# Layer norm, causal linear attention, residual, then an int8-quantised feed-forward layer

A Trainium2 kernel in raw Bass, and a series of changes to it. Each change is traced through the code, then its result is given.

The kernel runs in two phases over 64 tiles of 128 rows (batch 8, length 1024, width 512). The first phase normalises x, projects it, runs chunked causal linear attention with a running state, adds the residual, spills the result to `x1_spill` and keeps four statistics per row. The second phase derives one global quantisation scale from those statistics, then streams each tile through scale and shift (ACT), rounding (DVE), transpose and matmul (PE), scaling back and the residual add (DVE). Buffers are rings indexed by tile number, and every engine has its own instruction stream. Hand-placed semaphores order them: `upto(i, t)` is 8i + t + 1 in the second phase, so a wait on it means that the named stage has finished that tile.

## The inputs

The reference program's inputs, by name, type and shape:

~~~text
L0_attn_x: float32 [8, 1024, 512]
L0_attn_qkv_w: float32 [1536, 512]
L0_attn_qkv_b: float32 [1536]
L0_attn_out_w: float32 [512, 512]
L0_attn_out_b: float32 [512]
L0_ffn_weight_int8: int8 [512, 512]
L0_ffn_weight_scale: float32 [512, 1]
L0_ffn_bias: float32 [512]
~~~

## The kernel

This version passes the check below. Parts that the changes do not touch are left out, as marked.

~~~python
from contextlib import ExitStack
import numpy as np
import concourse.bass as bass
from concourse import mybir
ALU = mybir.AluOpType
ACT = mybir.ActivationFunctionType
AX = mybir.AxisListType
F32 = mybir.dt.float32
F32R = mybir.dt.float32r
BF16 = mybir.dt.bfloat16
I8 = mybir.dt.int8
I32 = mybir.dt.int32
P = 128
LN_EPS = 1e-05
FEATURE_EPS = 1e-06
DEN_EPS = 1e-06
SCALE_EPS = 1e-05
INT8_MAX = 127.0
ROUND_MAGIC = 12582912.0
def build(nc, x, qkv_wt, qk_b, v_b, out_wt, out_b, ffn_wt, ffn_scale, ffn_bias, out):
    B, L, E = x.shape
    HEADS = 16
    D = E // HEADS
    EC = E // P
    CHUNK = P
    CB = L // CHUNK
    GROUP = 2
    GT = GROUP * CHUNK
    N = B * CB
    HG = HEADS // 4
    QK = 2 * HG
    VW = D + 1
    HB = HEADS // 2
    AHEAD = 2 * GROUP
    LN_STEPS = 5
    x_t = x.rearrange("b (c p) e -> (b c) p e", p=P)
    out_t = out.rearrange("b (c p) e -> (b c) p e", p=P)
    x1_spill = nc.dram_tensor("x1_spill", (N, P, E), F32, kind="Internal").ap()
    def tile_of(dram, n):
        return dram[n] if isinstance(n, int) else dram[bass.ds(n, 1)].rearrange("a p e -> (a p) e")
    with ExitStack() as top:
        def sem(name):
            return top.enter_context(nc.semaphore(name))
        def buf(stack, name, shape, dt=F32):
            return stack.enter_context(nc.sbuf_tensor(name, shape, dt))
        ident = buf(top, "ident", [P, P])
        ident_bf = buf(top, "ident_bf", [P, P], BF16)
        all_stats = buf(top, "all_stats", [P, B, CB, 4])
        ffn_i8 = buf(top, "ffn_i8", [P, EC, E // 4], I32)
        ffn_w = buf(top, "ffn_w", [P, EC, E], BF16)
        dq_row = buf(top, "dq_row", [P, E])
        fb_row = buf(top, "fb_row", [P, E])
        w_loaded = [sem(f"w_loaded{i}") for i in range(2)]
        consts_loaded = [sem(f"const_loaded{i}") for i in range(6)]
        pool_consts = sem("pool_consts")
        bias_ready = sem("bias_ready")
        w_hi_done = sem("w_hi_done")
        w_lo_done = sem("w_lo_done")
# ... lines 59 to 95 left out
        def upto(b, c, per=1, k=None):
            return (b * CB + c) * per + (per if k is None else k)
        def upto_inner(b, c, per=1, k=None):
            return (b * (CB - 1) + c) * per + (per if k is None else k)
        def batches(eng, body):
            body(0, True, False)
            with eng.Fori(1, B - 1) as b:
                body(b, False, False)
            body(B - 1, False, True)
        with ExitStack() as one:
# ... lines 106 to 140 left out
            def bank(name, shape):
                return one.enter_context(nc.psum_tensor(name, shape, F32))
# ... lines 143 to 147 left out
            UNITS = [[("xt", 0)] + [("qk", i) for i in range(6)],
# ... lines 149 to 154 left out
            def _(sp):
                def load_x(c):
                    sp.dma_start(xs[:, c, :], x_t[c]).then_inc(x_loaded[c], 16)
                load_x(0)
                load_x(1)
                for i in range(EC):
                    if i >= 2:
                        sp.wait_ge(w_lo_done, i - 1)
                    sp.dma_start(stage[:, i % 2, :], qkv_wt[i * P:(i + 1) * P, :]).then_inc(w_loaded[i % 2], 16)
                for c in range(2, CB):
                    load_x(c)
                for h in range(2):
                    sp.wait_ge(w_lo_done, EC - 1 + h)
                    sp.dma_start(stage[:, h, 0:2 * E].rearrange("p (c n) -> p c n", c=2),
                                 out_wt[2 * h * P:2 * (h + 1) * P, :].rearrange("(c p) n -> p c n", p=P)
                                 ).then_inc(w_loaded[h], 16)
                def store_x1(b, c):
                    sp.wait_ge(x1_ready, upto(b, c))
                    sp.dma_start(tile_of(x1_spill, b * CB + c), xs[:, c % CB, :]).then_inc(x1_stored[c % CB], 16)
                def body(b, first, last):
                    for c in range(CB):
                        if first and c == 0:
                            continue
                        store_x1(b, c - 1)
                        if last and c > 0:
                            continue
                        p = (c - 1) % CB
                        sp.wait_ge(x1_stored[p], (b if c == 0 else b + 1) * 16)
                        sp.wait_ge(x1_read, upto(b, c - 1))
                        sp.dma_start(xs[:, p, :], tile_of(x_t, b * CB + (c - 1 + CB))).then_inc(x_loaded[p], 16)
                batches(sp, body)
                store_x1(B - 1, CB - 1)
                for c in range(CB):
                    sp.wait_ge(x1_stored[c], 16 * B)
            @block.gpsimd
            def _(pool):
                pool.memset(ident[:, :], 0.0).then_inc(pool_consts, 1)
                pool.memset(state[:, :, :, :], 0.0).then_inc(pool_consts, 1)
                pool.memset(v1[:, :, :, :, :], 1.0).then_inc(pool_consts, 1)
                pool.wait_ge(pool_consts, 3)
                pool.affine_select(out=ident[:, :], in_=ident[:, :], compare_op=ALU.not_equal, fill=1.0,
                                   base=0, pattern=[[-1, P]], channel_multiplier=1).then_inc(pool_consts, 1)
                def add_bias(b, c):
                    pool.wait_ge(xn_ready, upto(b, c))
                    pool.tensor_tensor(xs[:, c % CB, :], xs[:, c % CB, :], o_bias[:, :], ALU.add).then_inc(xb_ready, 1)
                pool.wait_ge(consts_loaded[2], 16)
                for c in range(AHEAD):
                    add_bias(0, c)
                def body(b, first, last):
                    for c in range(CB):
                        for r in range(4):
                            pool.wait_ge(sc_copied, upto(b, c, 4, r + 1))
                            pool.nop(nofuse=True)
                            pool.affine_select(out=am[:, r, :, :], in_=am[:, r, :, :], compare_op=ALU.is_ge,
                                               fill=0.0, base=0, pattern=[[0, HG], [1, CHUNK]],
                                               channel_multiplier=-1).then_inc(masked, 1)
                            if r == 1 and not (last and c >= CB - AHEAD):
                                add_bias(b, c + AHEAD)
                batches(pool, body)
            @block.tensor
            def _(pe):
                last_user = [None, None]
                def take_bank(b, kind, c, i):
                    n = unit_bank[(kind, c % GROUP if kind == "xt" else i)]
                    if last_user[n]:
                        was, wc, wi = last_user[n]
                        if was == "xt":
                            pe.wait_ge(xt_lo_done, upto(b, wc))
                        elif was == "qk":
                            pe.wait_ge(qk_done, upto(b, wc, QK // GROUP, wi + 1))
                        else:
                            pe.wait_ge(v_done, upto(b, wc))
                    last_user[n] = (kind, c, i)
                    return unit[:, n, :]
                def transpose_x(b, c):
                    dst = take_bank(b, "xt", c, 0)
                    pe.wait_ge(xn_ready, upto(b, c))
                    for i in range(EC):
                        mm = pe.transpose(dst[:, i * P:(i + 1) * P], xn[:, c % GROUP, i * P:(i + 1) * P], ident[:, :])
                    mm.then_inc(xt_ready, 1)
                def project_qk(b, g, i):
                    f = ((i + HG) % QK) * P
                    dst = take_bank(b, "qk", GROUP * g, i)
                    if i == 0:
                        pe.wait_ge(xt_lo_done, upto(b, GROUP * g + 1))
                    terms = [(k, wp, xp) for k in range(EC) for wp, xp in ((w_hi, xt_hi), (w_hi, xt_lo), (w_lo, xt_hi))]
                    for n, (k, wp, xp) in enumerate(terms):
                        mm = pe.matmul(dst[:, 0:GT], wp[:, k, f:f + P], xp[:, g % 2, k, :],
                                       start=(n == 0), stop=(n == len(terms) - 1))
                    mm.then_inc(qk_ready, 1)
                def project_v(b, g, j):
                    dst = take_bank(b, "v", GROUP * g + j, j)
                    terms = [(k, wp, xp) for k in range(EC) for wp, xp in ((w_hi, xt_hi), (w_lo, xt_hi), (w_hi, xt_lo))]
                    for n, (k, wp, xp) in enumerate(terms):
                        mm = pe.matmul(dst, xp[:, g % 2, k, j * P:(j + 1) * P], wp[:, k, 2 * E:3 * E],
                                       start=(n == 0), stop=(n == len(terms) - 1))
                    mm.then_inc(v_ready, 1)
                def project(b, g, u):
                    (project_qk if u[0] == "qk" else project_v)(b, g, u[1])
                def place(c):
                    return (c // GROUP) % 2, slice(c % GROUP * P, (c % GROUP + 1) * P)
                def scores(b, c, r, first):
                    par, at = place(c)
                    if r == 0:
                        pe.wait_ge(qk_done, upto(b, c - c % GROUP, QK // GROUP, QK))
                    if not (first and c == 0 and r < 2):
                        pe.wait_ge(sc_copied, upto(b, c, 4, r - 1))
                    for g in range(HG):
                        mm = pe.matmul(sc[:, r % 2, g, :], k_t[D * r:D * (r + 1), par, g, at],
                                       q_t[D * r:D * (r + 1), par, g, at], start=True, stop=True)
                    mm.then_inc(sc_ready, 1)
                def transpose_attn(b, c):
                    pe.wait_ge(attn_ready, upto(b, c, 2))
                    if c % CB < CB - 1:
                        pe.wait_ge(kn_copied, upto_inner(b, c))
                    for i in range(EC):
                        mm = pe.transpose(misc[:, i * P:(i + 1) * P],
                                          attn[:, 4 * i:4 * i + 4, :].rearrange("p h d -> p (h d)"), ident[:, :])
                    mm.then_inc(at_ready, 1)
                def project_out(b, c):
                    pe.wait_ge(at_lo_done, upto(b, c))
                    terms = [(k, wp, xp) for k in range(EC) for wp, xp in ((wo_hi, at_hi), (wo_lo, at_hi), (wo_hi, at_lo))]
                    for n, (k, wp, xp) in enumerate(terms):
                        mm = pe.matmul(misc[:, :], xp[:, k, :], wp[:, k, :], start=(n == 0), stop=(n == len(terms) - 1))
                    mm.then_inc(op_ready, 1)
                def transpose_keys(b, c, first):
                    par, at = place(c)
                    if not (first and c == 0):
                        pe.wait_ge(x1_ready, upto(b, c - 1))
                    for g in range(HG):
                        mm = pe.transpose(misc[:, g * P:(g + 1) * P], k_t[:, par, g, at], ident[:, :])
                    mm.then_inc(kn_ready, 1)
# ... lines 287 to 329 left out
                def body(b, first, last):
                    if not first:
                        last_user[:] = [("v", j, j) for j in range(2)]
                    for c in range(CB):
                        g = c // GROUP + 1
                        todo = [] if last and g >= CB // GROUP else UNITS[c % GROUP][1:]
                        def projections(n):
                            for u in todo[:n]:
                                project(b, g, u)
                            del todo[:n]
                        todo = list(todo)
                        if not (last and c >= CB - AHEAD):
                            transpose_x(b, c + AHEAD)
                        scores(b, c, 0, first)
                        scores(b, c, 1, first)
                        if not (first and c == 0):
                            transpose_attn(b, c - 1)
                        projections(2)
                        scores(b, c, 2, first)
                        scores(b, c, 3, first)
                        if not (first and c == 0):
                            project_out(b, c - 1)
                        projections(1)
                        if c < CB - 1:
                            transpose_keys(b, c, first)
                        outputs(b, c, 0, first)
                        if c % GROUP == 0:
                            projections(1)
                        outputs(b, c, 1, first)
                        if c < CB - 1:
                            keys_values(b, c, 0, first)
                        projections(1)
                        if c < CB - 1:
                            keys_values(b, c, 1, first)
                        projections(len(todo))
# ... lines 365 to 368 left out
            def _(act):
# ... lines 370 to 377 left out
                def ln_root(b, g):
                    act.wait_ge(ln_var, b * (CB // GROUP) + g + 1)
                    act.activation(sq[:, :], ve[:, :], ACT.Sqrt).then_inc(ln_sqrt, 1)
                def split_x(b, c):
                    act.wait_ge(xt_ready, upto(b, c))
                    act.activation(xt_hi[:, (c // GROUP) % 2, :, c % GROUP * P:(c % GROUP + 1) * P],
                                   unit[:, unit_bank[("xt", c % GROUP)], :].rearrange("p (c n) -> p c n", c=EC),
                                   ACT.Copy).then_inc(xt_hi_done, 1)
                def copy_scores(b, c, r, first):
                    if r == 0 and not (first and c == 0):
                        act.wait_ge(o_ready, upto(b, c - 1, 2))
                    act.wait_ge(sc_ready, upto(b, c, 4, r + 1))
                    act.activation(am[:, r, :, :], sc[:, r % 2, :, :], ACT.Copy).then_inc(sc_copied, 1)
                def split_attn(b, c):
                    act.wait_ge(at_ready, upto(b, c))
                    act.activation(at_hi[:, :, :], misc[:, :].rearrange("p (c n) -> p c n", c=EC),
                                   ACT.Copy).then_inc(at_hi_done, 1)
                ln_root(0, 0)
                for c in range(GROUP):
                    split_x(0, c)
                for i in range(EC):
                    act.wait_ge(w_loaded[i % 2], 16 * (i // 2 + 1))
                    act.activation(w_hi[:, i, :], stage[:, i % 2, :], ACT.Copy).then_inc(w_hi_done, 1)
                ln_root(0, 1)
                for h in range(2):
                    act.wait_ge(w_loaded[h], 16 * (EC // 2 + 1))
                    act.activation(wo_hi[:, 2 * h:2 * h + 2, :], stage[:, h, 0:2 * E].rearrange("p (c n) -> p c n", c=2),
                                   ACT.Copy).then_inc(w_hi_done, 1)
                ln_root(0, 2)
                for c in range(GROUP, AHEAD):
                    split_x(0, c)
                act.wait_ge(consts_loaded[5], 16)
                act.activation(ffn_w[:, :, :], ffn_i8[:, :, :].bitcast(I8), ACT.Copy).then_inc(ffn_w_ready, 1)
                act.wait_ge(pool_consts, 4)
                act.activation(ident_bf[:, :], ident[:, :], ACT.Copy).then_inc(ffn_w_ready, 1)
                def body(b, first, last):
                    for c in range(CB):
                        if not (last and c >= CB - AHEAD):
                            split_x(b, c + AHEAD)
                        copy_scores(b, c, 0, first)
                        copy_scores(b, c, 1, first)
                        if not (first and c == 0):
                            split_attn(b, c - 1)
                        copy_scores(b, c, 2, first)
                        copy_scores(b, c, 3, first)
                        if c < CB - 1:
                            act.wait_ge(kn_ready, upto_inner(b, c))
                            act.activation(kn[:, :, :], misc[:, :].rearrange("p (g n) -> p g n", g=HG),
                                           ACT.Copy).then_inc(kn_copied, 1)
                        if c % GROUP == 1 and not (last and c // GROUP + 3 >= CB // GROUP):
                            ln_root(b, c // GROUP + 3)
                batches(act, body)
                split_attn(B - 1, CB - 1)
            @block.vector
            def _(dve):
                def ln_moments(b, g, first):
                    for j in range(GROUP):
                        c = GROUP * g + j
                        dve.wait_ge(x_loaded[c % CB], (b + c // CB + 1) * 16)
                        dve.bn_stats(stats[:, j, :], xs[:, c % CB, :]).then_inc(ln_stats, 1)
                    for j in range(GROUP):
                        dve.wait_ge(ln_stats, upto(b, GROUP * g + j))
                        dve.nop(nofuse=True)
                        dve.bn_aggr(mv[:, j, :], stats[:, j, :]).then_inc(ln_mv, 1)
                    dve.wait_ge(ln_mv, upto(b, GROUP * g + 1))
                    dve.tensor_scalar(ve[:, :], mv[:, :, 1], LN_EPS, None, ALU.add).then_inc(ln_var, 1)
                def ln_normalise(b, g):
                    n = b * (CB // GROUP) + g
                    dve.wait_ge(ln_sqrt, n + 1)
                    dve.reciprocal(r0[:, :], sq[:, :]).then_inc(ln_step, 1)
                    dve.wait_ge(ln_step, n * LN_STEPS + 1)
                    dve.tensor_tensor(t0[:, :], r0[:, :], r0[:, :], ALU.mult).then_inc(ln_step, 1)
                    dve.wait_ge(ln_step, n * LN_STEPS + 2)
                    dve.tensor_tensor(t1[:, :], t0[:, :], ve[:, :], ALU.mult).then_inc(ln_step, 1)
                    dve.wait_ge(ln_step, n * LN_STEPS + 3)
                    dve.tensor_scalar(t2[:, :], t1[:, :], -0.5, 1.5, ALU.mult, ALU.add).then_inc(ln_step, 1)
                    dve.wait_ge(ln_step, n * LN_STEPS + 4)
                    dve.tensor_tensor(rstd[:, :], r0[:, :], t2[:, :], ALU.mult).then_inc(ln_step, 1)
                    dve.wait_ge(ln_step, n * LN_STEPS + 5)
                    for j in range(GROUP):
# ... lines 458 to 460 left out
                        dve.tensor_scalar(xn[:, j, :], xs[:, c % CB, :], mv[:, j, 0:1], rstd[:, j:j + 1],
                                          ALU.subtract, ALU.mult).then_inc(xn_ready, 1)
                def split_x(b, c):
                    par, at = (c // GROUP) % 2, slice(c % GROUP * P, (c % GROUP + 1) * P)
                    dve.wait_ge(xt_hi_done, upto(b, c))
                    dve.tensor_tensor(xt_lo[:, par, :, at], unit[:, unit_bank[("xt", c % GROUP)], :].rearrange("p (c n) -> p c n", c=EC),
                                      xt_hi[:, par, :, at].bitcast(F32), ALU.subtract).then_inc(xt_lo_done, 1)
                def finish_projection(b, g, u):
                    kind, i = u
                    if kind == "qk":
                        f = (i + HG) % QK
                        dve.wait_ge(qk_ready, upto(b, GROUP * g, QK // GROUP, i + 1))
                        dve.tensor_scalar((k_t if i < HG else q_t)[:, g % 2, i % HG, :], unit[:, unit_bank[u], 0:GT],
                                          qk_bias_eps[:, f:f + 1], FEATURE_EPS, ALU.add, ALU.max).then_inc(qk_done, 1)
                    else:
                        dve.wait_ge(v_ready, upto(b, GROUP * g + i))
                        dve.tensor_tensor(v1[:, g % 2, i, :, 0:D], unit[:, unit_bank[u], :].rearrange("p (h d) -> p h d", h=HEADS),
                                          v_bias[:, :].rearrange("p (h d) -> p h d", h=HEADS), ALU.add).then_inc(v_done, 1)
                def split_attn(b, c):
                    dve.wait_ge(at_hi_done, upto(b, c))
                    dve.tensor_tensor(at_lo[:, :, :], misc[:, :].rearrange("p (c n) -> p c n", c=EC),
                                      at_hi[:, :, :].bitcast(F32), ALU.subtract).then_inc(at_lo_done, 1)
                def residual(b, c):
                    dve.wait_ge(op_ready, upto(b, c))
                    dve.wait_ge(xb_ready, upto(b, c))
                    dve.tensor_tensor(xs[:, c % CB, :], misc[:, :], xs[:, c % CB, :], ALU.add).then_inc(x1_ready, 1)
                def x1_moments(b, c):
                    p = c % CB
                    dve.wait_ge(x1_ready, upto(b, c))
                    dve.bn_stats(stats2[:, :], xs[:, p, :]).then_inc(stats2_ready, 1)
                    dve.wait_ge(stats2_ready, upto(b, c))
                    dve.tensor_reduce(recent_stats[:, p, 2:3], xs[:, p, :], AX.X, ALU.max)
                    dve.bn_aggr(recent_stats[:, p, 0:2], stats2[:, :])
                    dve.tensor_reduce(recent_stats[:, p, 3:4], xs[:, p, :], AX.X, ALU.min).then_inc(x1_read, 1)
                def keep_stats(b):
                    dve.wait_ge(x1_read, upto(b, CB - 1))
                    dst = all_stats[:, b] if isinstance(b, int) else all_stats[:, bass.ds(b, 1)].rearrange("p a c s -> p (a c) s")
                    dve.tensor_copy(dst, recent_stats[:, :, :]).then_inc(batch_stats, 1)
                def den_max(b, c, half):
                    dve.wait_ge(o_ready, upto(b, c, 2, half + 1))
                    dve.tensor_scalar(den[:, half, :], o[:, half, 0:HB * VW].rearrange("p (h w) -> p h w", w=VW)[:, :, D],
                                      DEN_EPS, None, ALU.max).then_inc(den_ready, 1)
                def den_reciprocal(b, c, half):
                    dve.wait_ge(den_ready, upto(b, c, 2, half + 1))
                    dve.reciprocal(rden[:, half, :], den[:, half, :]).then_inc(rden_ready, 1)
                def normalise(b, c, half, first):
                    if half == 0 and not (first and c == 0):
                        dve.wait_ge(at_ready, upto(b, c - 1))
                    dve.wait_ge(rden_ready, upto(b, c, 2, half + 1))
                    dve.tensor_tensor(attn[:, half * HB:(half + 1) * HB, :],
                                      o[:, half, 0:HB * VW].rearrange("p (h w) -> p h w", w=VW)[:, :, 0:D],
                                      rden[:, half, :].unsqueeze(2).to_broadcast([P, HB, D]), ALU.mult).then_inc(attn_ready, 1)
                def add_to_state(b, c, half):
                    dve.wait_ge(st_ready, upto_inner(b, c, 2, half + 1))
                    if c > 0:
                        dve.wait_ge(s_updated, upto_inner(b, c - 1, 2, half + 1))
                    for r in range(4):
                        own = state[D * r:D * (r + 1), 2 * half:2 * half + 2, r, :]
                        new = st[D * r:D * (r + 1), 0:8 * VW].rearrange("p (g h w) -> p g h w", g=2, h=4)[:, :, r, :]
                        if c == 0:
                            ins = dve.tensor_copy(own, new)
                        else:
                            ins = dve.tensor_tensor(own, new, own, ALU.add)
                    ins.then_inc(s_updated, 1)
                ln_moments(0, 0, True)
                ln_normalise(0, 0)
                dve.wait_ge(consts_loaded[0], 16)
                dve.tensor_scalar(qk_bias_eps[:, :], qk_bias[:, :], FEATURE_EPS, None, ALU.add).then_inc(bias_ready, 1)
                for c in range(GROUP):
                    split_x(0, c)
# ... lines 531 to 536 left out
                for h in range(2):
                    dve.wait_ge(w_hi_done, EC + h + 1)
                    dve.tensor_tensor(wo_lo[:, 2 * h:2 * h + 2, :], stage[:, h, 0:2 * E].rearrange("p (c n) -> p c n", c=2),
                                      wo_hi[:, 2 * h:2 * h + 2, :].bitcast(F32), ALU.subtract).then_inc(w_lo_done, 1)
                dve.wait_ge(bias_ready, 1)
                dve.wait_ge(consts_loaded[1], 16)
# ... lines 543 to 549 left out
                ln_normalise(0, 2)
                def body(b, first, last):
                    for c in range(CB):
                        g = c // GROUP + 1
                        todo = [] if last and g >= CB // GROUP else list(UNITS[c % GROUP][1:])
                        def projections(n):
                            for u in todo[:n]:
                                finish_projection(b, g, u)
                            del todo[:n]
                        next_ln = c % GROUP == 1 and not (last and g + 2 >= CB // GROUP)
                        if not (last and c >= CB - AHEAD):
                            split_x(b, c + AHEAD)
                        if not (first and c == 0):
                            split_attn(b, c - 1)
                        projections(2)
                        if next_ln:
                            ln_moments(b, g + 2, first)
                        if not (first and c == 0):
                            residual(b, c - 1)
                        projections(1)
                        if next_ln:
                            ln_normalise(b, g + 2)
                        if not (first and c == 0):
                            x1_moments(b, c - 1)
                            if c == 0:
                                keep_stats(b - 1)
                        den_max(b, c, 0)
                        den_reciprocal(b, c, 0)
                        if c % GROUP == 0:
                            projections(1)
                        normalise(b, c, 0, first)
                        den_max(b, c, 1)
                        den_reciprocal(b, c, 1)
                        normalise(b, c, 1, first)
                        if c < CB - 1:
                            add_to_state(b, c, 0)
                        projections(1)
                        if c < CB - 1:
                            add_to_state(b, c, 1)
                        projections(len(todo))
# ... lines 590 to 594 left out
        with ExitStack() as two:
            RING = CB
# ... lines 597 to 600 left out
            t1_all = buf(two, "t1_all", [P, N])
            t2_all = buf(two, "t2_all", [P, N])
            rstd_all = buf(two, "rstd_all", [P, N])
            above = buf(two, "above", [P, N])
            below = buf(two, "below", [P, N])
            far = buf(two, "far", [P, N])
            absmax = buf(two, "absmax", [P, N])
            row_max = buf(two, "row_max", [P, 1])
            all_max = buf(two, "all_max", [P, 1])
            x_scale = buf(two, "x_scale", [P, 1])
            inv_scale = buf(two, "inv_scale", [P, 1])
            affine = buf(two, "affine", [P, B, 2, CB])
            cur = buf(two, "cur", [P, 2, CB])
            dq = buf(two, "dq", [P, E])
            x1 = buf(two, "x1", [P, RING, E])
            x1b = buf(two, "x1b", [P, 4, E])
            u = buf(two, "u", [P, 4, E])
            xq = buf(two, "xq", [P, 4, E], BF16)
            xq_t = buf(two, "xq_t", [P, 2, EC, P], BF16)
            y = buf(two, "y", [P, 4, E])
            res = buf(two, "res", [P, 4, E])
            tp = [two.enter_context(nc.psum_tensor(f"tp{i}", [P, 2 * EC, P], BF16)) for i in range(2)]
            acc = [two.enter_context(nc.psum_tensor(f"acc{i}", [P, E], F32)) for i in range(4)]
            x1_loaded = [sem(f"x1_loaded{i}") for i in range(RING)]
            res_stored = [sem(f"res_stored{i}") for i in range(4)]
            step2 = sem("step2")
            root_ready = sem("root_ready")
            all_max_ready = sem("all_max_ready")
            row_max_ready = sem("row_max_ready")
            affine_ready = sem("affine_ready")
            dq_ready = sem("dq_ready")
            cur_ready = sem("cur_ready")
# ... lines 633 to 641 left out
            def rounds(eng, body):
                body(0, True, False)
                with eng.Fori(1, B - 1) as i:
                    body(i, False, False)
                body(B - 1, False, True)
            LEAD = RING - 2
            @block2.sync
            def _(sp):
                for t in range(LEAD):
                    sp.dma_start(x1[:, t, :], x1_spill[t]).then_inc(x1_loaded[t], 16)
                def body(i, first, last):
                    for t in range(RING):
                        if not (last and t + LEAD >= RING):
                            p = (t + LEAD) % RING
                            if not (first and t + LEAD < RING):
                                sp.wait_ge(x1b_ready, upto(i, t + LEAD - RING))
                                sp.wait_ge(u_ready, upto(i, t + LEAD - RING))
                            sp.dma_start(x1[:, p, :], tile_of(x1_spill, i * RING + (t + LEAD))).then_inc(x1_loaded[p], 16)
                        sp.wait_ge(res_ready, upto(i, t))
                        sp.dma_start(tile_of(out_t, i * RING + t), res[:, t % 4, :]).then_inc(res_stored[t % 4], 16)
                rounds(sp, body)
                for s in res_stored:
                    sp.wait_ge(s, 16 * (N // 4))
            @block2.gpsimd
            def _(pool):
                pool.wait_ge(row_max_ready, 1)
                pool.partition_all_reduce(all_max[:, :], row_max[:, :], P, bass.bass_isa.ReduceOp.max).then_inc(all_max_ready, 1)
                def body(i, first, last):
                    for t in range(RING):
                        pool.wait_ge(x1_loaded[t], (i + 1) * 16)
                        if not (first and t < 4):
                            pool.wait_ge(res_ready, upto(i, t - 4))
                        pool.tensor_tensor(x1b[:, t % 4, :], x1[:, t, :], fb_row[:, :], ALU.add).then_inc(x1b_ready, 1)
                rounds(pool, body)
            @block2.tensor
            def _(pe):
                def transpose(i, t, first):
                    pe.wait_ge(xq_ready, upto(i, t))
                    if not (first and t < 2):
                        pe.wait_ge(xq_t_ready, upto(i, t - 2))
                    for k in range(EC):
                        mm = pe.transpose(tp[t % 2][:, k, :], xq[:, t % 4, k * P:(k + 1) * P], ident_bf[:, :])
                    mm.then_inc(tp_ready, 1)
                def multiply(i, t, first):
                    pe.wait_ge(xq_t_ready, upto(i, t))
                    if not (first and t < 4):
                        pe.wait_ge(y_ready, upto(i, t - 4))
                    for k in range(EC):
                        mm = pe.matmul(acc[t % 4][:, :], xq_t[:, t % 2, k, :], ffn_w[:, k, :], start=(k == 0), stop=(k == EC - 1))
                    mm.then_inc(acc_ready, 1)
                pe.wait_ge(ffn_w_ready, 2)
                def body(i, first, last):
                    for t in range(RING):
                        transpose(i, t, first)
                        if not (first and t == 0):
                            multiply(i, t - 1, first)
                rounds(pe, body)
                multiply(B - 1, RING - 1, False)
            @block2.scalar
            def _(act):
                act.wait_ge(step2, 1)
                act.activation(sq_all[:, :], ve_all[:, :], ACT.Sqrt).then_inc(root_ready, 1)
                act.wait_ge(affine_ready, 2)
                def fetch(i, first):
                    if not first:
                        act.wait_ge(u_ready, upto(i, -1))
                    src = affine[:, i] if isinstance(i, int) else affine[:, bass.ds(i, 1)].rearrange("p a s c -> p (a s) c")
                    act.activation(cur[:, :, :], src, ACT.Copy).then_inc(cur_ready, 1)
                    act.wait_ge(cur_ready, i + 1)
                def scale_tile(i, t, first):
                    act.wait_ge(x1_loaded[t], (i + 1) * 16)
                    if not (first and t < 4):
                        act.wait_ge(xq_ready, upto(i, t - 4))
                    act.activation(u[:, t % 4, :], x1[:, t, :], ACT.Identity, bias=cur[:, 1, t:t + 1],
                                   scale=cur[:, 0, t:t + 1]).then_inc(u_ready, 1)
                def copy_transposed(i, t, first):
                    act.wait_ge(tp_ready, upto(i, t))
                    if not (first and t < 2):
                        act.wait_ge(acc_ready, upto(i, t - 2))
                    act.activation(xq_t[:, t % 2, :, :], tp[t % 2][:, 0:EC, :], ACT.Copy).then_inc(xq_t_ready, 1)
                def body(i, first, last):
                    fetch(i, first)
                    for t in range(RING):
                        scale_tile(i, t, first)
                        if not (first and t < 2):
                            copy_transposed(i, t - 2, first)
                rounds(act, body)
                for t in range(RING - 2, RING):
                    copy_transposed(B - 1, t, False)
            @block2.vector
            def _(dve):
                def col(k):
                    return all_stats[:, :, :, k].rearrange("p b c -> p (b c)")
                n = [0]
                def after():
                    dve.wait_ge(step2, n[0])
                def step(ins):
                    n[0] += 1
                    ins.then_inc(step2, 1)
                dve.wait_ge(batch_stats, B)
                step(dve.tensor_scalar(ve_all[:, :], col(1), LN_EPS, None, ALU.add))
                step(dve.tensor_tensor(above[:, :], col(2), col(0), ALU.subtract))
                step(dve.tensor_tensor(below[:, :], col(0), col(3), ALU.subtract))
                after()
                step(dve.tensor_tensor(far[:, :], above[:, :], below[:, :], ALU.max))
                dve.wait_ge(root_ready, 1)
                step(dve.reciprocal(r0_all[:, :], sq_all[:, :]))
                after()
                step(dve.tensor_tensor(t0_all[:, :], r0_all[:, :], r0_all[:, :], ALU.mult))
                after()
                step(dve.tensor_tensor(t1_all[:, :], t0_all[:, :], ve_all[:, :], ALU.mult))
                after()
                step(dve.tensor_scalar(t2_all[:, :], t1_all[:, :], -0.5, 1.5, ALU.mult, ALU.add))
# ... lines 755 to 758 left out
                after()
                dve.tensor_reduce(row_max[:, :], absmax[:, :], AX.X, ALU.max).then_inc(row_max_ready, 1)
                dve.wait_ge(all_max_ready, 1)
                step(dve.tensor_scalar(x_scale[:, :], all_max[:, :], 1.0 / INT8_MAX, SCALE_EPS, ALU.mult, ALU.max))
# ... lines 763 to 765 left out
                scale_of = affine[:, :, 0, :]
                dve.tensor_scalar(scale_of, rstd_all[:, :].rearrange("p (b c) -> p b c", b=B), inv_scale[:, 0:1], None,
                                  ALU.mult).then_inc(affine_ready, 1)
                dve.wait_ge(affine_ready, 1)
                dve.scalar_tensor_tensor(out=affine[:, :, 1, :], in0=all_stats[:, :, :, 0], scalar=-1.0, in1=scale_of,
                                         op0=ALU.mult, op1=ALU.mult).then_inc(affine_ready, 1)
                dve.tensor_scalar(dq[:, :], dq_row[:, :], x_scale[:, 0:1], None, ALU.mult).then_inc(dq_ready, 1)
                def quantise(i, t, first):
                    dve.wait_ge(u_ready, upto(i, t))
                    if not (first and t < 4):
                        dve.wait_ge(tp_ready, upto(i, t - 4))
                    dve.tensor_scalar(xq[:, t % 4, :], u[:, t % 4, :], ROUND_MAGIC, ROUND_MAGIC, ALU.add, ALU.subtract
                                      ).then_inc(xq_ready, 1)
                def scale_back(i, t, first):
                    dve.wait_ge(acc_ready, upto(i, t))
                    if not (first and t < 4):
                        dve.wait_ge(res_ready, upto(i, t - 4))
                    dve.tensor_tensor(y[:, t % 4, :], acc[t % 4][:, :], dq[:, :], ALU.mult).then_inc(y_ready, 1)
                def add_residual(i, t, first):
                    dve.wait_ge(y_ready, upto(i, t))
                    dve.wait_ge(x1b_ready, upto(i, t))
                    if not (first and t < 4):
                        dve.wait_ge(res_stored[t % 4], (i * 2 + t // 4) * 16)
                    dve.tensor_tensor(res[:, t % 4, :], y[:, t % 4, :], x1b[:, t % 4, :], ALU.add).then_inc(res_ready, 1)
                dve.wait_ge(dq_ready, 1)
                BACK = 2
                def body(i, first, last):
                    for t in range(RING):
                        quantise(i, t, first)
                        if not (first and t < BACK):
                            scale_back(i, t - BACK, first)
                        if not (first and t < BACK + 1):
                            add_residual(i, t - BACK - 1, first)
                rounds(dve, body)
                for t in range(RING - BACK, RING + 1):
                    if t < RING:
                        scale_back(B - 1, t, False)
                    add_residual(B - 1, t - 1, False)
def kernel(L0_attn_x, L0_attn_qkv_w, L0_attn_qkv_b, L0_attn_out_w, L0_attn_out_b, L0_ffn_weight_int8,
           L0_ffn_weight_scale, L0_ffn_bias):
    import concourse.bacc as bacc
    from concourse.bass_utils import run_bass_kernel_spmd
    nc = bacc.Bacc("TRN2", target_bir_lowering=False, num_devices=1)
    E = L0_attn_x.shape[-1]
    arrays = {
        "x": L0_attn_x,
        "qkv_wt": np.asarray(L0_attn_qkv_w).T,
        "qk_b": np.asarray(L0_attn_qkv_b)[:2 * E].reshape(-1, P).T,
        "v_b": np.asarray(L0_attn_qkv_b)[2 * E:],
        "out_wt": np.asarray(L0_attn_out_w).T,
        "out_b": L0_attn_out_b,
        "ffn_wt": np.ascontiguousarray(np.asarray(L0_ffn_weight_int8).T).view(np.int32),
        "ffn_scale": L0_ffn_weight_scale,
        "ffn_bias": L0_ffn_bias,
    }
    arrays = {name: np.ascontiguousarray(a) for name, a in arrays.items()}
    ins = [nc.dram_tensor(name, a.shape, mybir.dt.from_np(a.dtype), kind="ExternalInput").ap() for name, a in arrays.items()]
    out = nc.dram_tensor("out", arrays["x"].shape, F32, kind="ExternalOutput").ap()
    build(nc, *ins, out)
    r = run_bass_kernel_spmd(nc, [arrays], core_ids=[0])
    return r.results[0]["out"]
~~~

## The check

Each version is built for the chip and then run in the instruction-level simulator with its race detector on. The run must end, and the outputs must be finite and agree with the reference within bounds. A version can fail by a data race (a PSUM bank conflict among them), a semaphore race, a deadlock, NaN or inf, wrong values, a read of memory that it has not written, or a refusal by the build. The simulator fills memory that was never written with NaN and refuses most reads of bytes that still belong to an earlier tile.

## Change 1, to the kernel above

~~~diff
--- before.py
+++ after.py
@@ -723,11 +723,10 @@
                     fetch(i, first)
                     for t in range(RING):
                         scale_tile(i, t, first)
-                        if not (first and t < 2):
-                            copy_transposed(i, t - 2, first)
+                        if not (first and t == 0):
+                            copy_transposed(i, t - 1, first)
                 rounds(act, body)
-                for t in range(RING - 2, RING):
-                    copy_transposed(B - 1, t, False)
+                copy_transposed(B - 1, RING - 1, False)
             @block2.vector
             def _(dve):
                 def col(k):
~~~

The scalar engine in the second phase now runs copy_transposed one tile behind scale_tile instead of two, and its tail copies one tile instead of two. Two things are to be checked: whether the waits on tp_ready, xq_t_ready and acc_ready can always be met in the new issue order, and whether each xq_t slot is overwritten only after multiply has read its previous tile.

`upto(i, t)` is 8i + t + 1, so below t is the global tile number. ACT now issues `scale_tile` t, then `copy_transposed` t − 1. That copy waits on `tp_ready` for transpose t − 1, which PE issues right behind multiply t − 3. The transpose needs quantise t − 1, whose u tile comes from a `scale_tile` earlier on ACT, and copy t − 3. Multiply t − 3 needs copy t − 3 and y of tile t − 7. On DVE, quantise t − 1 stands behind `scale_back` t − 4 and `add_residual` t − 5. Every one of these rests on older ACT entries, so no wait points forward. Round 0 copies tiles 0 to 6, each later round copies 8i − 1 to 8i + 6, and the tail copies 63: 64 increments.

`xq_t` has two slots. From tile 2 on, copy t waits, before it writes, on `acc_ready` for `upto(i, t - 2)`, raised by the last matmul of multiply t − 2, the reader of that same slot. At t = −1, Python's `t % 2` is 1, and 8i − 1 is odd. The slot is free whenever it is written.

Verdict: it passes the check.

Result: the version passed the check.

## Change 2, on top of change 1

~~~diff
--- before.py
+++ after.py
@@ -669,9 +669,9 @@
                 def body(i, first, last):
                     for t in range(RING):
                         pool.wait_ge(x1_loaded[t], (i + 1) * 16)
-                        if not (first and t < 4):
-                            pool.wait_ge(res_ready, upto(i, t - 4))
-                        pool.tensor_tensor(x1b[:, t % 4, :], x1[:, t, :], fb_row[:, :], ALU.add).then_inc(x1b_ready, 1)
+                        if not (first and t < 2):
+                            pool.wait_ge(res_ready, upto(i, t - 2))
+                        pool.tensor_tensor(x1b[:, t % 2, :], x1[:, t, :], fb_row[:, :], ALU.add).then_inc(x1b_ready, 1)
                 rounds(pool, body)
             @block2.tensor
             def _(pe):
@@ -680,23 +680,23 @@
                     if not (first and t < 2):
                         pe.wait_ge(xq_t_ready, upto(i, t - 2))
                     for k in range(EC):
-                        mm = pe.transpose(tp[t % 2][:, k, :], xq[:, t % 4, k * P:(k + 1) * P], ident_bf[:, :])
+                        mm = pe.transpose(tp[t % 2][:, k, :], xq[:, t % 2, k * P:(k + 1) * P], ident_bf[:, :])
                     mm.then_inc(tp_ready, 1)
                 def multiply(i, t, first):
                     pe.wait_ge(xq_t_ready, upto(i, t))
-                    if not (first and t < 4):
-                        pe.wait_ge(y_ready, upto(i, t - 4))
+                    if not (first and t < 2):
+                        pe.wait_ge(y_ready, upto(i, t - 2))
                     for k in range(EC):
-                        mm = pe.matmul(acc[t % 4][:, :], xq_t[:, t % 2, k, :], ffn_w[:, k, :], start=(k == 0), stop=(k == EC - 1))
+                        mm = pe.matmul(acc[t % 2][:, :], xq_t[:, t % 2, k, :], ffn_w[:, k, :], start=(k == 0), stop=(k == EC - 1))
                     mm.then_inc(acc_ready, 1)
                 pe.wait_ge(ffn_w_ready, 2)
+                transpose(0, 0, True)
                 def body(i, first, last):
                     for t in range(RING):
-                        transpose(i, t, first)
-                        if not (first and t == 0):
-                            multiply(i, t - 1, first)
+                        if not (last and t == RING - 1):
+                            transpose(i, t + 1, first)
+                        multiply(i, t, first)
                 rounds(pe, body)
-                multiply(B - 1, RING - 1, False)
             @block2.scalar
             def _(act):
                 act.wait_ge(step2, 1)
@@ -710,9 +710,9 @@
                     act.wait_ge(cur_ready, i + 1)
                 def scale_tile(i, t, first):
                     act.wait_ge(x1_loaded[t], (i + 1) * 16)
-                    if not (first and t < 4):
-                        act.wait_ge(xq_ready, upto(i, t - 4))
-                    act.activation(u[:, t % 4, :], x1[:, t, :], ACT.Identity, bias=cur[:, 1, t:t + 1],
+                    if not (first and t < 2):
+                        act.wait_ge(xq_ready, upto(i, t - 2))
+                    act.activation(u[:, t % 2, :], x1[:, t, :], ACT.Identity, bias=cur[:, 1, t:t + 1],
                                    scale=cur[:, 0, t:t + 1]).then_inc(u_ready, 1)
                 def copy_transposed(i, t, first):
                     act.wait_ge(tp_ready, upto(i, t))
@@ -771,35 +771,32 @@
                 dve.tensor_scalar(dq[:, :], dq_row[:, :], x_scale[:, 0:1], None, ALU.mult).then_inc(dq_ready, 1)
                 def quantise(i, t, first):
                     dve.wait_ge(u_ready, upto(i, t))
-                    if not (first and t < 4):
-                        dve.wait_ge(tp_ready, upto(i, t - 4))
-                    dve.tensor_scalar(xq[:, t % 4, :], u[:, t % 4, :], ROUND_MAGIC, ROUND_MAGIC, ALU.add, ALU.subtract
+                    if not (first and t < 2):
+                        dve.wait_ge(tp_ready, upto(i, t - 2))
+                    dve.tensor_scalar(xq[:, t % 2, :], u[:, t % 2, :], ROUND_MAGIC, ROUND_MAGIC, ALU.add, ALU.subtract
                                       ).then_inc(xq_ready, 1)
-                def scale_back(i, t, first):
+                def finish(i, t, first):
                     dve.wait_ge(acc_ready, upto(i, t))
-                    if not (first and t < 4):
-                        dve.wait_ge(res_ready, upto(i, t - 4))
-                    dve.tensor_tensor(y[:, t % 4, :], acc[t % 4][:, :], dq[:, :], ALU.mult).then_inc(y_ready, 1)
+                    dve.tensor_tensor(y[:, t % 2, :], acc[t % 2][:, :], dq[:, :], ALU.mult).then_inc(y_ready, 1)
                 def add_residual(i, t, first):
                     dve.wait_ge(y_ready, upto(i, t))
                     dve.wait_ge(x1b_ready, upto(i, t))
                     if not (first and t < 4):
                         dve.wait_ge(res_stored[t % 4], (i * 2 + t // 4) * 16)
-                    dve.tensor_tensor(res[:, t % 4, :], y[:, t % 4, :], x1b[:, t % 4, :], ALU.add).then_inc(res_ready, 1)
+                    dve.tensor_tensor(res[:, t % 4, :], y[:, t % 2, :], x1b[:, t % 2, :], ALU.add).then_inc(res_ready, 1)
                 dve.wait_ge(dq_ready, 1)
-                BACK = 2
+                quantise(0, 0, True)
                 def body(i, first, last):
                     for t in range(RING):
-                        quantise(i, t, first)
-                        if not (first and t < BACK):
-                            scale_back(i, t - BACK, first)
-                        if not (first and t < BACK + 1):
-                            add_residual(i, t - BACK - 1, first)
+                        if not (first and t == 0):
+                            finish(i, t - 1, first)
+                        if not (last and t == RING - 1):
+                            quantise(i, t + 1, first)
+                        if not (first and t == 0):
+                            add_residual(i, t - 1, first)
                 rounds(dve, body)
-                for t in range(RING - BACK, RING + 1):
-                    if t < RING:
-                        scale_back(B - 1, t, False)
-                    add_residual(B - 1, t - 1, False)
+                finish(B - 1, RING - 1, False)
+                add_residual(B - 1, RING - 1, False)
 def kernel(L0_attn_x, L0_attn_qkv_w, L0_attn_qkv_b, L0_attn_out_w, L0_attn_out_b, L0_ffn_weight_int8,
            L0_ffn_weight_scale, L0_ffn_bias):
     import concourse.bacc as bacc
~~~

The second phase now cycles x1b, u, xq, y and acc through two slots, issues transpose and quantise one tile ahead, and replaces scale_back with finish, which has no res_ready wait. Two things are to be checked: whether finish overwrites a y slot only after add_residual has read it, and whether the waits among the engines form no cycle in the new order.

Iteration t on DVE issues `finish` t − 1, `quantise` t + 1, `add_residual` t − 1. `add_residual` t − 2 therefore stands ahead of `finish` t − 1. `finish` t, the next writer of that y slot, stands behind `add_residual` t − 1, which waits on `y_ready` from `finish` t − 1. The Trainium skill's page "PSUM — Partial Sum Buffer" calls VectorE's queue strict FIFO, so the old y tile is read before it is overwritten. The other slots wait two tiles back: u on `xq_ready`, xq on `tp_ready`, acc on `y_ready`, x1b on `res_ready`.

For cycles, order step t as scale t + 1, quantise t + 1, `add_residual` t − 1, transpose t + 1, copy t, multiply t, `finish` t. Quantise needs `finish` t − 1 and transpose t − 1; transpose needs multiply t − 1 and copy t − 1; copy needs scale t + 1 and multiply t − 2; multiply needs `finish` t − 2. The x1b add of tile t − 1 needs `add_residual` t − 3, and the load of tile t + 1 stands behind the store of t − 6. All lie earlier, and prologue and tail give each stage 64 tiles.

Verdict: it passes the check.

Result: the version passed the check.

## Change 3, to the kernel above

~~~diff
--- before.py
+++ after.py
@@ -680,7 +680,7 @@
                     if not (first and t < 2):
                         pe.wait_ge(xq_t_ready, upto(i, t - 2))
                     for k in range(EC):
-                        mm = pe.transpose(tp[t % 2][:, k, :], xq[:, t % 4, k * P:(k + 1) * P], ident_bf[:, :])
+                        mm = pe.transpose(tp[t % 2][:, k, :], xq[:, t % 2, k * P:(k + 1) * P], ident_bf[:, :])
                     mm.then_inc(tp_ready, 1)
                 def multiply(i, t, first):
                     pe.wait_ge(xq_t_ready, upto(i, t))
~~~

The second phase's transpose now selects its xq slot by t % 2, while quantise still selects it by t % 4. Two things are to be checked: whether the xq slot that transpose reads holds the tile announced by the xq_ready count it waited for, and whether quantise's tp_ready wait covers the last read of the slot it overwrites.

`quantise` writes `xq[:, t % 4, :]` and adds one to `xq_ready`. For tile 2 it writes slot 2 and brings the count to 3. `transpose` for tile 2 waits for that 3, but then reads `xq[:, t % 2, ...]`, which is slot 0. Slot 0 was written by `quantise` of tile 0 and is next written for tile 4. The count announces slot 2 while the read takes slot 0. Tile 3 likewise reads slot 1, which holds tile 1.

`quantise` of tile 4 waits for `tp_ready` of 1, which covers only transpose 0, while transpose 2 also reads slot 0. DVE reaches it behind `scale_back` 1, which waits for multiply 1, and PE issues transpose 2 ahead of multiply 1. The Trainium skill's page "TensorE: Matmul & The Clock Gate" states that MATMULs complete in program order, so transpose 2 steadily finds tile 0 in the slot: no race, but stale data.

`acc` for tile 2 is then tile 0's product, and `add_residual` adds it to tile 2's x1b. Every tile with `t % 4` of 2 or 3, 32 of 64, is stored with another tile's feed-forward result.

Verdict: it gives wrong values.

Result: the version gave wrong values.

~~~text
output 0 (8, 1024, 512): relative error 4.201e-01 (under 2e-2 is asked for); farthest at (0, 507, 251): 10.547222137451172 for -1.4644789695739746
~~~

## Change 4, on top of change 2

~~~diff
--- before.py
+++ after.py
@@ -9,7 +9,6 @@
 F32R = mybir.dt.float32r
 BF16 = mybir.dt.bfloat16
 I8 = mybir.dt.int8
-I32 = mybir.dt.int32
 P = 128
 LN_EPS = 1e-05
 FEATURE_EPS = 1e-06
@@ -46,7 +45,7 @@
         ident = buf(top, "ident", [P, P])
         ident_bf = buf(top, "ident_bf", [P, P], BF16)
         all_stats = buf(top, "all_stats", [P, B, CB, 4])
-        ffn_i8 = buf(top, "ffn_i8", [P, EC, E // 4], I32)
+        ffn_i8 = buf(top, "ffn_i8", [P, EC, E], I8)
         ffn_w = buf(top, "ffn_w", [P, EC, E], BF16)
         dq_row = buf(top, "dq_row", [P, E])
         fb_row = buf(top, "fb_row", [P, E])
@@ -204,7 +203,6 @@
                     for c in range(CB):
                         for r in range(4):
                             pool.wait_ge(sc_copied, upto(b, c, 4, r + 1))
-                            pool.nop(nofuse=True)
                             pool.affine_select(out=am[:, r, :, :], in_=am[:, r, :, :], compare_op=ALU.is_ge,
                                                fill=0.0, base=0, pattern=[[0, HG], [1, CHUNK]],
                                                channel_multiplier=-1).then_inc(masked, 1)
@@ -407,7 +405,7 @@
                 for c in range(GROUP, AHEAD):
                     split_x(0, c)
                 act.wait_ge(consts_loaded[5], 16)
-                act.activation(ffn_w[:, :, :], ffn_i8[:, :, :].bitcast(I8), ACT.Copy).then_inc(ffn_w_ready, 1)
+                act.activation(ffn_w[:, :, :], ffn_i8[:, :, :], ACT.Copy).then_inc(ffn_w_ready, 1)
                 act.wait_ge(pool_consts, 4)
                 act.activation(ident_bf[:, :], ident[:, :], ACT.Copy).then_inc(ffn_w_ready, 1)
                 def body(b, first, last):
@@ -437,7 +435,6 @@
                         dve.bn_stats(stats[:, j, :], xs[:, c % CB, :]).then_inc(ln_stats, 1)
                     for j in range(GROUP):
                         dve.wait_ge(ln_stats, upto(b, GROUP * g + j))
-                        dve.nop(nofuse=True)
                         dve.bn_aggr(mv[:, j, :], stats[:, j, :]).then_inc(ln_mv, 1)
                     dve.wait_ge(ln_mv, upto(b, GROUP * g + 1))
                     dve.tensor_scalar(ve[:, :], mv[:, :, 1], LN_EPS, None, ALU.add).then_inc(ln_var, 1)
@@ -488,8 +485,8 @@
                     p = c % CB
                     dve.wait_ge(x1_ready, upto(b, c))
                     dve.bn_stats(stats2[:, :], xs[:, p, :]).then_inc(stats2_ready, 1)
+                    dve.tensor_reduce(recent_stats[:, p, 2:3], xs[:, p, :], AX.X, ALU.max)
                     dve.wait_ge(stats2_ready, upto(b, c))
-                    dve.tensor_reduce(recent_stats[:, p, 2:3], xs[:, p, :], AX.X, ALU.max)
                     dve.bn_aggr(recent_stats[:, p, 0:2], stats2[:, :])
                     dve.tensor_reduce(recent_stats[:, p, 3:4], xs[:, p, :], AX.X, ALU.min).then_inc(x1_read, 1)
                 def keep_stats(b):
@@ -607,20 +604,22 @@
             absmax = buf(two, "absmax", [P, N])
             row_max = buf(two, "row_max", [P, 1])
             all_max = buf(two, "all_max", [P, 1])
+            int8_max = buf(two, "int8_max", [P, 1])
+            ratio = buf(two, "ratio", [P, 1])
             x_scale = buf(two, "x_scale", [P, 1])
             inv_scale = buf(two, "inv_scale", [P, 1])
             affine = buf(two, "affine", [P, B, 2, CB])
             cur = buf(two, "cur", [P, 2, CB])
             dq = buf(two, "dq", [P, E])
             x1 = buf(two, "x1", [P, RING, E])
-            x1b = buf(two, "x1b", [P, 4, E])
-            u = buf(two, "u", [P, 4, E])
-            xq = buf(two, "xq", [P, 4, E], BF16)
+            x1b = buf(two, "x1b", [P, 2, E])
+            u = buf(two, "u", [P, 2, E])
+            xq = buf(two, "xq", [P, 2, E], BF16)
             xq_t = buf(two, "xq_t", [P, 2, EC, P], BF16)
-            y = buf(two, "y", [P, 4, E])
+            y = buf(two, "y", [P, 2, E])
             res = buf(two, "res", [P, 4, E])
             tp = [two.enter_context(nc.psum_tensor(f"tp{i}", [P, 2 * EC, P], BF16)) for i in range(2)]
-            acc = [two.enter_context(nc.psum_tensor(f"acc{i}", [P, E], F32)) for i in range(4)]
+            acc = [two.enter_context(nc.psum_tensor(f"acc{i}", [P, E], F32)) for i in range(2)]
             x1_loaded = [sem(f"x1_loaded{i}") for i in range(RING)]
             res_stored = [sem(f"res_stored{i}") for i in range(4)]
             step2 = sem("step2")
@@ -741,6 +740,7 @@
                 step(dve.tensor_scalar(ve_all[:, :], col(1), LN_EPS, None, ALU.add))
                 step(dve.tensor_tensor(above[:, :], col(2), col(0), ALU.subtract))
                 step(dve.tensor_tensor(below[:, :], col(0), col(3), ALU.subtract))
+                step(dve.memset(int8_max[:, :], INT8_MAX))
                 after()
                 step(dve.tensor_tensor(far[:, :], above[:, :], below[:, :], ALU.max))
                 dve.wait_ge(root_ready, 1)
@@ -810,7 +810,7 @@
         "v_b": np.asarray(L0_attn_qkv_b)[2 * E:],
         "out_wt": np.asarray(L0_attn_out_w).T,
         "out_b": L0_attn_out_b,
-        "ffn_wt": np.ascontiguousarray(np.asarray(L0_ffn_weight_int8).T).view(np.int32),
+        "ffn_wt": np.asarray(L0_ffn_weight_int8).T,
         "ffn_scale": L0_ffn_weight_scale,
         "ffn_bias": L0_ffn_bias,
     }
~~~

This loads the FFN weights as int8, removes two nops, moves a tensor_reduce ahead of the stats2_ready wait, shrinks five buffers to two slots, and adds int8_max with a memset. Two things are to be checked: whether affine_select and bn_aggr start only after the sc_copied, ln_stats and stats2_ready waits, and whether every step2 wait matches its producers with the memset counted.

The wait on `sc_copied` asks for 4(8b + c) + r + 1, the count that `copy_scores` of the same r gives, and it still stands in front of `affine_select`. Each `bn_aggr` keeps its `ln_stats` wait of 8b + 2g + j + 1, the count of its own `bn_stats`. The removed nops moved no data, and the Trainium skill's page "Advanced Engine Details and Errata" has an engine instruction wait for semaphore readiness. The moved `tensor_reduce` reads xs and writes column 2; the `stats2_ready` wait still precedes the `bn_aggr` that reads `stats2`.

`step` counts ve_all, above, below as 1 to 3 and the memset as 4. `after()` waits for `n[0]`, now 4, before `far`, which becomes 5; later `after()` waits grow with it. ACT's literal `act.wait_ge(step2, 1)` is met by the first step, ve_all.

The weights keep their bytes: 4 × 128 int32 or 4 × 512 int8 per partition, both read as int8. Indices into x1b, u, xq, y and acc are `t % 2`, guarded two tiles back, so two slots hold them.

Verdict: it passes the check.

Result: the version passed the check.

## Change 5, on top of change 2

~~~diff
--- before.py
+++ after.py
@@ -9,7 +9,6 @@
 F32R = mybir.dt.float32r
 BF16 = mybir.dt.bfloat16
 I8 = mybir.dt.int8
-I32 = mybir.dt.int32
 P = 128
 LN_EPS = 1e-05
 FEATURE_EPS = 1e-06
@@ -46,7 +45,7 @@
         ident = buf(top, "ident", [P, P])
         ident_bf = buf(top, "ident_bf", [P, P], BF16)
         all_stats = buf(top, "all_stats", [P, B, CB, 4])
-        ffn_i8 = buf(top, "ffn_i8", [P, EC, E // 4], I32)
+        ffn_i8 = buf(top, "ffn_i8", [P, EC, E], I8)
         ffn_w = buf(top, "ffn_w", [P, EC, E], BF16)
         dq_row = buf(top, "dq_row", [P, E])
         fb_row = buf(top, "fb_row", [P, E])
@@ -204,7 +203,6 @@
                     for c in range(CB):
                         for r in range(4):
                             pool.wait_ge(sc_copied, upto(b, c, 4, r + 1))
-                            pool.nop(nofuse=True)
                             pool.affine_select(out=am[:, r, :, :], in_=am[:, r, :, :], compare_op=ALU.is_ge,
                                                fill=0.0, base=0, pattern=[[0, HG], [1, CHUNK]],
                                                channel_multiplier=-1).then_inc(masked, 1)
@@ -407,7 +405,7 @@
                 for c in range(GROUP, AHEAD):
                     split_x(0, c)
                 act.wait_ge(consts_loaded[5], 16)
-                act.activation(ffn_w[:, :, :], ffn_i8[:, :, :].bitcast(I8), ACT.Copy).then_inc(ffn_w_ready, 1)
+                act.activation(ffn_w[:, :, :], ffn_i8[:, :, :], ACT.Copy).then_inc(ffn_w_ready, 1)
                 act.wait_ge(pool_consts, 4)
                 act.activation(ident_bf[:, :], ident[:, :], ACT.Copy).then_inc(ffn_w_ready, 1)
                 def body(b, first, last):
@@ -437,7 +435,6 @@
                         dve.bn_stats(stats[:, j, :], xs[:, c % CB, :]).then_inc(ln_stats, 1)
                     for j in range(GROUP):
                         dve.wait_ge(ln_stats, upto(b, GROUP * g + j))
-                        dve.nop(nofuse=True)
                         dve.bn_aggr(mv[:, j, :], stats[:, j, :]).then_inc(ln_mv, 1)
                     dve.wait_ge(ln_mv, upto(b, GROUP * g + 1))
                     dve.tensor_scalar(ve[:, :], mv[:, :, 1], LN_EPS, None, ALU.add).then_inc(ln_var, 1)
@@ -488,8 +485,8 @@
                     p = c % CB
                     dve.wait_ge(x1_ready, upto(b, c))
                     dve.bn_stats(stats2[:, :], xs[:, p, :]).then_inc(stats2_ready, 1)
+                    dve.tensor_reduce(recent_stats[:, p, 2:3], xs[:, p, :], AX.X, ALU.max)
                     dve.wait_ge(stats2_ready, upto(b, c))
-                    dve.tensor_reduce(recent_stats[:, p, 2:3], xs[:, p, :], AX.X, ALU.max)
                     dve.bn_aggr(recent_stats[:, p, 0:2], stats2[:, :])
                     dve.tensor_reduce(recent_stats[:, p, 3:4], xs[:, p, :], AX.X, ALU.min).then_inc(x1_read, 1)
                 def keep_stats(b):
@@ -607,20 +604,22 @@
             absmax = buf(two, "absmax", [P, N])
             row_max = buf(two, "row_max", [P, 1])
             all_max = buf(two, "all_max", [P, 1])
+            int8_max = buf(two, "int8_max", [P, 1])
+            ratio = buf(two, "ratio", [P, 1])
             x_scale = buf(two, "x_scale", [P, 1])
             inv_scale = buf(two, "inv_scale", [P, 1])
             affine = buf(two, "affine", [P, B, 2, CB])
             cur = buf(two, "cur", [P, 2, CB])
             dq = buf(two, "dq", [P, E])
             x1 = buf(two, "x1", [P, RING, E])
-            x1b = buf(two, "x1b", [P, 4, E])
-            u = buf(two, "u", [P, 4, E])
-            xq = buf(two, "xq", [P, 4, E], BF16)
+            x1b = buf(two, "x1b", [P, 2, E])
+            u = buf(two, "u", [P, 2, E])
+            xq = buf(two, "xq", [P, 2, E], BF16)
             xq_t = buf(two, "xq_t", [P, 2, EC, P], BF16)
-            y = buf(two, "y", [P, 4, E])
+            y = buf(two, "y", [P, 2, E])
             res = buf(two, "res", [P, 4, E])
             tp = [two.enter_context(nc.psum_tensor(f"tp{i}", [P, 2 * EC, P], BF16)) for i in range(2)]
-            acc = [two.enter_context(nc.psum_tensor(f"acc{i}", [P, E], F32)) for i in range(4)]
+            acc = [two.enter_context(nc.psum_tensor(f"acc{i}", [P, E], F32)) for i in range(2)]
             x1_loaded = [sem(f"x1_loaded{i}") for i in range(RING)]
             res_stored = [sem(f"res_stored{i}") for i in range(4)]
             step2 = sem("step2")
@@ -810,7 +809,7 @@
         "v_b": np.asarray(L0_attn_qkv_b)[2 * E:],
         "out_wt": np.asarray(L0_attn_out_w).T,
         "out_b": L0_attn_out_b,
-        "ffn_wt": np.ascontiguousarray(np.asarray(L0_ffn_weight_int8).T).view(np.int32),
+        "ffn_wt": np.asarray(L0_ffn_weight_int8).T,
         "ffn_scale": L0_ffn_weight_scale,
         "ffn_bias": L0_ffn_bias,
     }
~~~

This loads the FFN weights as int8, removes two nops, moves a tensor_reduce ahead of the stats2_ready wait, shrinks five buffers to two slots, and declares int8_max and ratio. Two things are to be checked: whether the bytes loaded into ffn_i8 give ffn_w the same weights, and whether affine_select and bn_aggr start only after the sc_copied, ln_stats and stats2_ready waits.

The host transposes the 512 × 512 int8 weight, and the later `np.ascontiguousarray` lays it out in rows of 512 bytes. The int32 view named the same bytes as 128 words per row. In `ffn_i8` a partition holds 4 × 128 × 4 = 2048 bytes in the one form and 4 × 512 × 1 in the other. `mybir.dt.from_np` gives the source int8, matching the buffer's `I8`. The activation read int8 through `.bitcast(I8)` and now reads it directly, behind the unchanged `consts_loaded[5]` wait, so `ffn_w` gets the same values.

`affine_select` stays behind the `sc_copied` wait for 4(8b + c) + r + 1, the count of the copy into `am[:, r, :, :]`. `bn_aggr` stays behind `ln_stats` 8b + 2g + j + 1, its own `bn_stats`. The nops carried no data and no increment. The moved `tensor_reduce` reads xs, awaited through `x1_ready`, and writes column 2, while the `stats2_ready` wait still precedes the `bn_aggr` that reads `stats2`.

Every index into x1b, u, xq, y and acc is `t % 2`, with writers held by waits that cover tile t − 2, so two slots suffice.

Verdict: it passes the check.

Result: the version passed the check.

## Change 6, on top of change 2

~~~diff
--- before.py
+++ after.py
@@ -613,14 +613,14 @@
             cur = buf(two, "cur", [P, 2, CB])
             dq = buf(two, "dq", [P, E])
             x1 = buf(two, "x1", [P, RING, E])
-            x1b = buf(two, "x1b", [P, 4, E])
-            u = buf(two, "u", [P, 4, E])
-            xq = buf(two, "xq", [P, 4, E], BF16)
+            x1b = buf(two, "x1b", [P, 2, E])
+            u = buf(two, "u", [P, 2, E])
+            xq = buf(two, "xq", [P, 2, E], BF16)
             xq_t = buf(two, "xq_t", [P, 2, EC, P], BF16)
-            y = buf(two, "y", [P, 4, E])
+            y = buf(two, "y", [P, 2, E])
             res = buf(two, "res", [P, 4, E])
             tp = [two.enter_context(nc.psum_tensor(f"tp{i}", [P, 2 * EC, P], BF16)) for i in range(2)]
-            acc = [two.enter_context(nc.psum_tensor(f"acc{i}", [P, E], F32)) for i in range(4)]
+            acc = [two.enter_context(nc.psum_tensor(f"acc{i}", [P, E], F32)) for i in range(2)]
             x1_loaded = [sem(f"x1_loaded{i}") for i in range(RING)]
             res_stored = [sem(f"res_stored{i}") for i in range(4)]
             step2 = sem("step2")
@@ -723,10 +723,11 @@
                     fetch(i, first)
                     for t in range(RING):
                         scale_tile(i, t, first)
-                        if not (first and t == 0):
-                            copy_transposed(i, t - 1, first)
+                        if not (first and t < 2):
+                            copy_transposed(i, t - 2, first)
                 rounds(act, body)
-                copy_transposed(B - 1, RING - 1, False)
+                for t in range(RING - 2, RING):
+                    copy_transposed(B - 1, t, False)
             @block2.vector
             def _(dve):
                 def col(k):
~~~

The declarations of x1b, u, xq, y and acc shrink to two slots, and copy_transposed runs two tiles behind scale_tile instead of one. Two things are to be checked: whether the waits among scale_tile, copy_transposed, multiply, finish and quantise form no cycle at that distance, and whether each two-slot buffer is overwritten only after its previous tile has been read.

ACT issues `scale_tile` t + 2, then `copy_transposed` t. Order step t as scale t + 2, copy t, multiply t, `finish` t, quantise t + 2, `add_residual` t, transpose t + 2. Scale needs copy t − 1 ahead of it and quantise t. Copy needs transpose t, from step t − 2, and multiply t − 2. Multiply needs transpose t + 1, from step t − 1, and `finish` t − 2. Quantise needs `finish` t and transpose t; transpose t + 2 needs multiply t and copy t. The first two tiles of scale, quantise and transpose need no copy at all. Every requirement lies earlier, so there is no cycle; the tail copies tiles 62 and 63, making 64.

All indices into the shrunk buffers are `t % 2`, and `RING` is even. Before writing tile t, u waits on `xq_ready`, xq on `tp_ready`, acc on `y_ready`, x1b on `res_ready`, each for tile t − 2. For y, VectorE's strict FIFO queue runs `add_residual` t − 2 before `finish` t − 1, whose `y_ready` `add_residual` t − 1 awaits ahead of `finish` t. Each previous tile is read before its slot is rewritten.

Verdict: it passes the check.

Result: the version passed the check.
